# A change to a kernel

A Trainium2 kernel in raw Bass. Each change is traced through the code before it is run; then its result is given, and at the end why.

## The inputs

From the reference program:

~~~python
kernel_name = 'mk_conv_preact_d4_conv_nhwc128_r2_472845'
~~~

The reference program's inputs, by name, type and shape:

~~~text
x: float32 [1, 192, 192, 64]
L0_conv_mask: float32 [1, 192, 192]
L0_conv_ln1_w: float32 [64]
L0_conv_ln1_b: float32 [64]
L0_conv_Wl: float32 [64, 64]
L0_conv_Wr: float32 [64, 64]
L0_conv_Wlg: float32 [64, 64]
L0_conv_Wrg: float32 [64, 64]
L0_conv_Wog: float32 [64, 64]
L0_conv_ln2_w: float32 [64]
L0_conv_ln2_b: float32 [64]
L0_conv_Wout: float32 [64, 64]
L1_conv_mask: float32 [1, 192, 192]
L1_conv_ln_in_w: float32 [64]
L1_conv_ln_in_b: float32 [64]
L1_conv_w_a_p: float32 [64, 64]
L1_conv_b_a_p: float32 [64]
L1_conv_w_a_g: float32 [64, 64]
L1_conv_b_a_g: float32 [64]
L1_conv_w_b_p: float32 [64, 64]
L1_conv_b_b_p: float32 [64]
L1_conv_w_b_g: float32 [64, 64]
L1_conv_b_b_g: float32 [64]
L1_conv_w_g: float32 [64, 64]
L1_conv_b_g: float32 [64]
L1_conv_ln_out_w: float32 [64]
L1_conv_ln_out_b: float32 [64]
L1_conv_w_o: float32 [64, 64]
L1_conv_b_o: float32 [64]
L2_conv_norm_a: float32 [64]
L2_conv_norm_b: float32 [64]
L2_conv_Wl: float32 [64, 64]
L2_conv_bl: float32 [64]
L2_conv_Wr: float32 [64, 64]
L2_conv_br: float32 [64]
L2_conv_Wlg: float32 [64, 64]
L2_conv_blg: float32 [64]
L2_conv_Wrg: float32 [64, 64]
L2_conv_brg: float32 [64]
L2_conv_Wog: float32 [64, 64]
L2_conv_bog: float32 [64]
L2_conv_on_a: float32 [64]
L2_conv_on_b: float32 [64]
L2_conv_Wo: float32 [64, 64]
L2_conv_bo: float32 [64]
L3_conv_mask: bool [1, 192]
L3_conv_W_lr: float32 [64, 256]
L3_conv_W_gate: float32 [64, 64]
L3_conv_ln_w: float32 [64]
L3_conv_ln_b: float32 [64]
L3_conv_W_out: float32 [64, 64]
~~~

## The kernel

This version passes the check below. Parts that the changes do not touch are left out, as marked.

~~~python
from contextlib import ExitStack
import concourse.bass as bass
from concourse import mybir
F32 = mybir.dt.float32
BF16 = mybir.dt.bfloat16
U8 = mybir.dt.uint8
ALU = mybir.AluOpType
ACT = mybir.ActivationFunctionType
P = 128
C = 64
N = 192
HALF = N // 2
ROWS = 2
TILE = ROWS * N
TILES = HALF // ROWS
TAIL = N - P
COLS = 3 * C
RING = 4
TURNS = TILES // RING
PAIRS = RING // 2
PIECES = 6
SUBS = ROWS * TILES
GROUP = 4
GROUPS = C // GROUP
CHUNKS = TILE // P
LAYERS = 4
GN_EPS = 1e-5
LN_EPS = 1e-5
LN_W, LN_B, GATE_B, LN2_W, LN2_B, OUT_B, NCOL = 0, 1, 2, 3, 4, 5, 6
K_CENTRE, K_GROUP, K_IDENT, K_SEL, NCONST = 0, 128, 256, 384, 386
HAS_LN = (True, True, True, False)
IN_PARTS = (False, True, True, True)
HAS_MASK = (True, True, False, True)
GATE_FIRST = (True, False, True, False)
T_SCALE = (1.0, 1.0, 1.0 / N, 1.0)
def build_triangle_layers(nc, x_in, params, consts, mask3_k, mask3_row, x_out):
    scratch = nc.dram_tensor("x_scratch", [TILES, P, TILE], F32).ap()
    gate_dram = nc.dram_tensor("gate_scratch", [TILES, P, TILE], F32).ap()
    t_f32 = nc.dram_tensor("t_scratch", [C, N * N], F32).ap()
    t_bf16 = nc.dram_tensor("t_scratch_bf16", [C, N * N], BF16).ap()
    with ExitStack() as ctx:
        def sb(name, shape, dt=F32):
            return ctx.enter_context(nc.sbuf_tensor(name, shape, dt))
        def sem(name):
            return ctx.enter_context(nc.semaphore(name))
        def sems(name, n=RING):
            return [sem(f"{name}{i}") for i in range(n)]
# ... lines 48 to 56 left out
        act_out = sb("act_out", [P, 2, TILE])
# ... lines 58 to 68 left out
        out_bias = sb("out_bias", [P, 2])
        mask = sb("mask", [P, 2, N])
        mask_k8 = sb("mask_k8", [P, 2], U8)
        mask_k = sb("mask_k", [P, 2])
        mask_row8 = sb("mask_row8", [P, N], U8)
        k = sb("k", [P, NCONST])
        centre_bf = sb("centre_bf", [P, P], BF16)
        w_centre = sb("w_centre", [P, P])
        half_col = sb("half_col", [P, 2 * CHUNKS])
# ... lines 78 to 83 left out
        ps = ctx.enter_context(nc.psum_tensor("ps", [P, 8, 512], F32))
# ... lines 85 to 88 left out
        k_centre = k[:, K_CENTRE:K_CENTRE + P]
        k_group = k[:, K_GROUP:K_GROUP + P]
        k_ident = k[:, K_IDENT:K_IDENT + P]
        k_sel = k[:, K_SEL:K_SEL + 2]
        gn_mean, gn_dev, gn_q, gn_ve, gn_a, gn_b, gn_cb = (gn[:, i:i + 1] for i in range(7))
        x_loaded = sems("x_loaded", PIECES)
        in_loaded, gate_stored = sems("in_loaded"), sems("gate_stored")
        t_loaded, res_loaded, gate_loaded, new_stored = (
            sems(name, PAIRS) for name in ("t_loaded", "res_loaded", "gate_loaded", "new_stored"))
        planes_stored = sems("planes_stored", 2)
        consts_loaded, params_loaded, turned_stored = sem("consts_loaded"), sem("params_loaded"), sem("turned_stored")
        consts_ready, shift_ready, bias_mm, params_chain, params_ready = (
            sem("consts_ready"), sem("shift_ready"), sem("bias_mm"), sem("params_chain"), sem("params_ready"))
        mask_ready = sem("mask_ready")
        stats_done, gn_dve, gn_pe, gn_pool = sem("stats_done"), sem("gn_dve"), sem("gn_pe"), sem("gn_pool")
        a_z, a_cen, a_sq, a_var, a_ve, a_rstd, a_rb, a_bc, a_xn = (
            sem("a_" + s) for s in ("z", "cen", "sq", "var", "ve", "rstd", "rb", "bc", "xn"))
        a_hi, a_lo = sem("a_hi"), sem("a_lo")
        a_gate_mm, a_gate, a_proj, a_sig, a_masked, a_free = (
            sem("a_" + s) for s in ("gate_mm", "gate", "proj", "sig", "masked", "free"))
        b1_mm, b1_main, b1_tail = sem("b1_mm"), sem("b1_main"), sem("b1_tail")
        b2_z, b2_cen, b2_sq, b2_var, b2_std, b2_rstd, b2_rb, b2_bc, b2_zn = (
            sem("b2_" + s) for s in ("z", "cen", "sq", "var", "std", "rstd", "rb", "bc", "zn"))
        b2_aff, b2_val, b2_out, b2_gated, b2_new, b2_stat, b2_turned = (
            sem("b2_" + s) for s in ("aff", "val", "out", "gated", "new", "stat", "turned"))
        def x_src(l):
            return x_in if l == 0 else scratch
        def x_dst(l):
            return x_out if l == LAYERS - 1 else scratch
        def lr_view(l):
            flat = lr[:, :].bitcast(BF16)[:, 0:COLS * N] if l == 0 else lr[:, :]
            return flat.rearrange("p (c r) -> p c r", r=N)
        turned = lr[:, 0:N * HALF].rearrange("p (j i) -> p j i", i=HALF)
        x_all = lr[:, COLS * N // 2:].rearrange("p (t f) -> p t f", f=TILE)
        def t_dram(l):
            return t_bf16 if l == 0 else t_f32
        def t_tiles(l, n):
            return t_dram(l).rearrange("c (h t f) -> h c t f", h=2, f=TILE)[:, :, bass.ds(n, 2), :]
        def two_tiles(dram, n):
            return dram.rearrange("t p f -> p t f")[:, bass.ds(n, 2), :]
        def t_slots(l, s, count=1):
            if l == 0:
                return in_ring[:, s:s + count, :].bitcast(BF16)[:, :, 0:TILE]
            return in_ring[:, s:s + count, :]
        def plane_out(l, g):
            main = in_ring[:, 2 * g:2 * g + 2, :].rearrange("p a b -> p (a b)")
            tail = cen[:, g, :]
            if l == 0:
                main, tail = main.bitcast(BF16)[:, 0:GROUP * N], tail.bitcast(BF16)[:, 0:2 * N]
            return main.rearrange("p (d q) -> p d q", q=N), tail.rearrange("p (d q) -> p d q", q=N)
        def in_count(l):
            return 16 * TURNS * (l - 1)
        n_params = [4 + HAS_LN[l] + (1 if l < 2 else (2 if HAS_MASK[l] else 0)) for l in range(LAYERS)]
        def params_count(l):
            return 16 * sum(n_params[:l + 1])
        def gated_before(l):
            return sum(TILES for m in range(l) if not GATE_FIRST[m])
        def val_before(l):
            return sum(TILES for m in range(l) if GATE_FIRST[m])
        def parts_before(l):
            return sum(TILES for m in range(l) if IN_PARTS[m])
        def masked_before(l):
            return sum(SUBS for m in range(l) if HAS_MASK[m])
        def slot_free(eng, semaphore, value):
            if not (isinstance(value, int) and value <= 0):
                eng.wait_ge(semaphore, value)
        def over_tiles(eng, step, reach=RING):
            last = TURNS - reach // RING
            for s in range(RING):
                step(s, 0, s, TILES - 1 - s)
            with eng.Fori(1, last) as i:
                for s in range(RING):
                    step(i * RING + s, i, s, reach)
            for n in range(last * RING, TILES):
                step(n, n // RING, n % RING, TILES - 1 - n)
        block = ctx.enter_context(nc.Block())
        @block.sync
        def _(sp):
            sp.dma_start(k[:, :], consts).then_inc(consts_loaded, 16)
            def load_params(l):
                pr = params[l]
# ... lines 170 to 174 left out
                sp.dma_start(cols[:, l % 2, :], pr["cols"]).then_inc(params_loaded, 16)
                if "mask" in pr:
                    sp.dma_start(mask[:, :, :], pr["mask"]).then_inc(params_loaded, 16)
                elif HAS_MASK[l]:
                    sp.dma_start(mask_k8[:, :], mask3_k).then_inc(params_loaded, 16)
                    sp.dma_start(mask_row8[:, :], mask3_row).then_inc(params_loaded, 16)
# ... lines 181 to 184 left out
            def phase_a(l):
                src, used = x_src(l), (a_z if HAS_LN[l] else a_xn)
                lead = RING if HAS_LN[l] else 1
                def load(n, s):
                    sp.dma_start(in_ring[:, s, :], src[n, :, :]).then_inc(in_loaded[s], 16)
                def step(n, i, s, ahead):
                    if l and ahead >= RING + lead:
                        sp.wait_ge(used, l * TILES + n + lead + 1)
                        load(n + lead + RING, (s + lead) % RING)
                    sp.wait_ge(a_gate, l * TILES + n + 1)
                    sp.dma_start(gate_dram[n, :, :], gate_ring[:, s, :]).then_inc(gate_stored[s], 16)
                if l:
                    for n in range(RING):
                        load(n, n)
                    for n in range(lead):
                        sp.wait_ge(used, l * TILES + n + 1)
                        load(RING + n, n)
                over_tiles(sp, step, 2 * RING)
            def phase_b1(l):
                dram = t_dram(l).rearrange("(g d) (i j) -> g i d j", d=GROUP, j=N)
                for g in range(GROUPS):
                    main, tail = plane_out(l, g % 2)
                    sp.wait_ge(b1_main, l * GROUPS + g + 1)
                    sp.dma_start(dram[g, 0:P, :, :], main).then_inc(planes_stored[g % 2], 16)
                    sp.wait_ge(b1_tail, l * GROUPS + g + 1)
                    for e in range(2):
                        sp.dma_start(dram[g, P:N, e::2, :], tail[TAIL * e:TAIL * e + TAIL, :, :])\
                            .then_inc(planes_stored[g % 2], 16)
            def phase_b2(l):
                src, dst = x_src(l), x_dst(l)
                for s in range(2):
                    sp.wait_ge(planes_stored[s], (l + 1) * 48 * (GROUPS // 2))
                for s in range(RING):
                    sp.wait_ge(gate_stored[s], (l + 1) * 16 * TURNS)
                def load_t(n, s):
                    for h in range(2):
                        sp.dma_start(t_slots(l, s, 2)[C * h:C * h + C, :, :], t_tiles(l, n)[h, :, :, :])\
                            .then_inc(t_loaded[s // 2], 16)
                def load_gate(n, s):
                    sp.dma_start(gate_ring[:, s:s + 2, :], two_tiles(gate_dram, n)).then_inc(gate_loaded[s // 2], 16)
                def load_res(n, s):
                    sp.dma_start(res_ring[:, s:s + 2, :], two_tiles(src, n)).then_inc(res_loaded[s // 2], 16)
                def gate_used(n):
                    if GATE_FIRST[l]:
                        sp.wait_ge(b2_val, val_before(l) + n + 1)
                    else:
                        sp.wait_ge(b2_gated, gated_before(l) + n + 1)
                for n in range(0, RING, 2):
                    load_t(n, n)
                    load_gate(n, n)
                    load_res(n, n)
                for n in range(0, RING, 2):
                    sp.wait_ge(b2_z, l * TILES + n + 2)
                    load_t(RING + n, n)
                def step(n, i, s, ahead):
                    if s % 2 == 0:
                        return
                    if ahead >= 2 * RING:
                        sp.wait_ge(b2_z, l * TILES + n + RING + 1)
                        load_t(n - 1 + 2 * RING, s - 1)
                    if ahead >= RING:
                        gate_used(n)
                        load_gate(n - 1 + RING, s - 1)
                    sp.wait_ge(b2_new, l * TILES + n + 1)
                    if l != 1:
                        sp.dma_start(two_tiles(dst, n - 1), new_ring[:, s - 1:s + 1, :]).then_inc(new_stored[s // 2], 16)
                    if ahead >= RING:
                        load_res(n - 1 + RING, s - 1)
                over_tiles(sp, step, 2 * RING)
                if l == 1:
                    sp.wait_ge(b2_turned, TILES)
                    for h in range(2):
                        for h2 in range(2):
                            for r in range(ROWS):
                                s_ap = turned[C * h:C * h + C, h2 * HALF + r:(h2 + 1) * HALF:ROWS, :]
                                d_ap = scratch.rearrange("t (h c) (r h2 i) -> h h2 r c t i", h=2, r=ROWS, h2=2)
                                sp.dma_start(d_ap[h2, h, r, :, :, :], s_ap).then_inc(turned_stored, 16)
                    sp.wait_ge(turned_stored, 16 * 8)
                else:
                    stores = sum(1 for m in range(l + 1) if m != 1)
                    for s in range(PAIRS):
                        sp.wait_ge(new_stored[s], stores * 16 * TURNS)
            for l in range(LAYERS):
                phase_a(l)
                sp.wait_ge(a_free, (l + 1) * SUBS + 2)
                if l + 1 < LAYERS:
                    load_params(l + 1)
# ... lines 272 to 274 left out
        def _(pe):
            def params_biases(l):
                pe.wait_ge(params_loaded, params_count(l))
                pe.wait_ge(shift_ready, l + 1)
                if HAS_LN[l]:
                    nc.tensor.matmul(ps[:, 7, 0:512], shift_w[:, :], w_proj, start=True, stop=True)
                nc.tensor.matmul(ps[:, 6, 400:401], w_gate[:, :], shift_col[:, :], start=True, stop=True)
                nc.tensor.matmul(ps[:, 6, 402:403], w_out[:, :], cols[:, l % 2, LN2_B:LN2_B + 1],
                                 start=True, stop=True).then_inc(bias_mm, 1)
            def group_norm(l):
                pe.wait_ge(gn_dve, 7 * l + 1)
                nc.tensor.matmul(ps[:, 6, 0:1], k_group, mv[:, 0:1], start=True, stop=True).then_inc(gn_pe, 1)
                pe.wait_ge(gn_dve, 7 * l + 4)
                nc.tensor.matmul(ps[:, 6, 2:3], k_group, gn_q, start=True, stop=True).then_inc(gn_pe, 1)
                pe.wait_ge(gn_dve, 7 * l + 6)
                nc.tensor.matmul(ps[:, 6, 4:5], k_centre, gn_b, start=True, stop=True).then_inc(gn_pe, 1)
            def phase_a(l):
                base = l * TILES
                ln = HAS_LN[l]
                pe.wait_ge(gn_dve, 7 * (l + 1))
                pe.wait_ge(params_ready, l + 1)
                passes = ((0, 0), (1, 0), (0, 1)) if IN_PARTS[l] else ((0, 0),)
                def moving(part, s):
                    return xn_parts[:, s % 2, part, :] if IN_PARTS[l] else val[:, s % 2, :]
                def gate_weights(part):
                    return w_gate_parts[:, part, :] if IN_PARTS[l] else w_gate[:, :]
                def proj_weights(part, h):
                    return w_parts[:, part, h, :] if IN_PARTS[l] else w_whole[:, h, :]
                def centre(n, i, s):
                    if l:
                        pe.wait_ge(in_loaded[s], in_count(l) + 16 * (i + 1))
                    slot_free(pe, a_sq, base + n - 1)
                    x = in_ring[:, s, :] if l else x_all[:, n, :]
                    nc.tensor.matmul(ps[:, s % 2, 0:TILE], w_centre[:, :], x, start=True, stop=True).then_inc(a_z, 1)
                def variance(n, s):
                    pe.wait_ge(a_sq, base + n + 1)
                    slot_free(pe, a_xn, base + n - 1)
                    for j in range(CHUNKS):
                        mm = nc.tensor.matmul(ps[:, 2, TILE + 2 * j:TILE + 2 * j + 2],
                                              sq[:, s % 2, P * j:P * j + P], k_sel, start=True, stop=True)
                    mm.then_inc(a_var, 1)
                def spread(n, s, newest):
                    pe.wait_ge(a_rb, base + n + 1)
                    pe.wait_ge(a_ve, base + newest + 1)
                    for j in range(CHUNKS):
                        mm = nc.tensor.transpose(ps[:, 2, P * j:P * j + P], rb[:, s % 2, P * j:P * j + P], k_ident)
                    mm.then_inc(a_bc, 1)
                def gate(n, s):
                    if IN_PARTS[l]:
                        pe.wait_ge(a_lo, parts_before(l) + n + 1)
                    else:
                        pe.wait_ge(a_hi, base + n + 1)
                    slot_free(pe, a_gate, base + n)
                    for w, x in passes:
                        mm = nc.tensor.matmul(ps[:, 3, 0:TILE], gate_weights(w), moving(x, s),
                                              start=(w, x) == passes[0], stop=(w, x) == passes[-1])
                    mm.then_inc(a_gate_mm, 1)
                def project(n, s, r):
                    m = ROWS * n + r
                    pe.wait_ge(a_free, l * SUBS + m + 1)
                    banks = [ps[:, 4 + 2 * r + h, 0:2 * COLS].rearrange("p (v c) -> p v c", v=2) for h in range(2)]
                    for w, x in passes:
# ... lines 337 to 341 left out
                    for w, x in passes:
                        start, stop = (w, x) == passes[0], (w, x) == passes[-1]
                        for h in range(2):
                            for e in range(2):
                                mm = nc.tensor.matmul(banks[h][TAIL * e:TAIL * e + TAIL, :, P:COLS],
                                                      moving(x, s)[:, N * r + P:N * r + N],
                                                      proj_weights(w, h)[:, 2 * P + P * e:3 * P + P * e],
                                                      start=start, stop=stop, skip_group_check=True)
                    mm.then_inc(a_proj, 1)
                def step(n, i, s, ahead):
                    gate(n, s)
                    project(n, s, 0)
                    if ln and ahead >= 1:
                        spread(n + 1, (s + 1) % RING, n + min(ahead, 2))
                    if ln and ahead >= 4:
                        centre(n + 4, i + 1, s)
                    project(n, s, 1)
                    if ln and ahead >= 3:
                        variance(n + 3, (s + 3) % RING)
# ... lines 361 to 369 left out
            def phase_b1(l):
                v = lr_view(l)
                pe.wait_ge(a_free, (l + 1) * SUBS + 2)
                def main_lr(d):
                    return v[:, d, :], v[:, C + d, :]
                def tail_lr(d):
                    e = d % 2
                    return (v[TAIL * e:TAIL * e + TAIL, 2 * C + d // 2, :],
                            v[TAIL * e:TAIL * e + TAIL, 2 * C + C // 2 + d // 2, :])
                for g in range(GROUPS):
# ... lines 380 to 382 left out
                    if g >= 2:
                        pe.wait_ge(b1_main, l * GROUPS + g - 1)
                        pe.wait_ge(b1_tail, l * GROUPS + g - 1)
                    for part, first in ((main_lr, True), (tail_lr, False)):
                        for pair in range(2):
                            q = slice(N * pair, N * pair + N)
                            start, stop = first and pair == 0, not first and pair == 1
                            even, odd = GROUP * g + 2 * pair, GROUP * g + 2 * pair + 1
                            for e, d in enumerate((even, odd)):
                                left, right = part(d)
                                nc.tensor.matmul(ps[:, b + e, q], left[:, 0:P], right, start=start, stop=stop,
                                                 skip_group_check=True)
                            for e, d in enumerate((even, odd)):
                                left, right = part(d)
                                mm = nc.tensor.matmul(ps[TAIL * e:TAIL * e + TAIL, b + 2, q], left[:, P:N], right,
                                                      start=start, stop=stop, skip_group_check=True)
                    mm.then_inc(b1_mm, 1)
            def phase_b2(l):
                base = l * TILES
                w_c = centre_bf[:, :] if l == 0 else k_centre
                def centre(n, i, s):
                    pe.wait_ge(t_loaded[s // 2], 32 * (l * TURNS + i + 1))
                    slot_free(pe, b2_sq, base + n - 1)
                    nc.tensor.matmul(ps[:, s % 2, 0:TILE], w_c, t_slots(l, s)[:, 0, :], start=True, stop=True).then_inc(b2_z, 1)
                def variance(n, s):
                    pe.wait_ge(b2_sq, base + n + 1)
                    slot_free(pe, b2_std, base + n - 1)
                    for j in range(CHUNKS):
                        mm = nc.tensor.matmul(ps[:, 6 + s % 2, 2 * j:2 * j + 2],
                                              sq[:, s % 2, P * j:P * j + P], k_sel, start=True, stop=True)
                    mm.then_inc(b2_var, 1)
                def spread(n, s):
                    pe.wait_ge(b2_rb, base + n + 1)
                    slot_free(pe, b2_zn, base + n - 1)
                    for j in range(CHUNKS):
                        mm = nc.tensor.transpose(ps[:, 2 + s % 2, P * j:P * j + P], rb[:, s % 2, P * j:P * j + P],
                                                 k_ident)
                    mm.then_inc(b2_bc, 1)
                def out(n, s):
                    if GATE_FIRST[l]:
                        pe.wait_ge(b2_val, val_before(l) + n + 1)
                    else:
                        pe.wait_ge(b2_zn, base + n + 1)
                    if GATE_FIRST[l]:
                        slot_free(pe, b2_new, base + n - 1)
                    else:
                        slot_free(pe, b2_gated, gated_before(l) + n - 1)
                    nc.tensor.matmul(ps[:, 4 + s % 2, 0:TILE], w_out_s[:, l % 2, :],
                                     (val if GATE_FIRST[l] else xn)[:, s % 2, :], start=True, stop=True)\
                        .then_inc(b2_out, 1)
                lead = 0 if GATE_FIRST[l] else 1
                def step(n, i, s, ahead):
                    if ahead >= 3:
                        variance(n + 3, (s + 3) % RING)
                    if ahead >= 4:
                        centre(n + 4, i + 1, s)
                    if ahead >= 2:
                        spread(n + 2, (s + 2) % RING)
                    if ahead >= lead:
                        out(n + lead, (s + lead) % RING)
                if l + 1 < LAYERS:
                    pe.wait_ge(params_ready, l + 2)
                for n in range(4):
                    centre(n, 0, n)
                for n in range(3):
                    variance(n, n)
                for n in range(2):
                    spread(n, n)
                if lead:
                    out(0, 0)
                over_tiles(pe, step)
            pe.wait_ge(consts_ready, 1)
            params_biases(0)
            group_norm(0)
            for l in range(LAYERS):
                phase_a(l)
                phase_b1(l)
                phase_b2(l)
                if l + 1 < LAYERS:
                    group_norm(l + 1)
        @block.scalar
        def _(act):
            def phase_a(l):
                base = l * TILES
                ln = HAS_LN[l]
                act.wait_ge(gn_dve, 7 * (l + 1))
                act.wait_ge(params_ready, l + 1)
                def centred(n, s):
                    act.wait_ge(a_z, base + n + 1)
                    slot_free(act, a_xn, base + n - RING + 1)
                    slot_free(act, a_var, base + n - 1)
                    nc.scalar.activation(cen[:, s, :], ps[:, s % 2, 0:TILE], ACT.Identity, bias=gn_cb)\
                        .then_inc(a_cen, 1)
                    nc.scalar.activation(sq[:, s % 2, :], ps[:, s % 2, 0:TILE], ACT.Square, bias=gn_cb)\
                        .then_inc(a_sq, 1)
                def spread(n, s):
                    act.wait_ge(a_rstd, base + n + 1)
                    slot_free(act, a_bc, base + n - 1)
                    nc.scalar.activation(rb[:, s % 2, :].rearrange("p (a c) -> p a c", c=C),
                                         rstd[:, s % 2, :].rearrange("p (a o) -> p a o", o=1)
                                         .broadcast_to([P, 2 * CHUNKS, C]), ACT.Copy).then_inc(a_rb, 1)
                def plain(n, i, s):
                    act.wait_ge(in_loaded[s], in_count(l) + 16 * (i + 1))
                    slot_free(act, a_lo, parts_before(l) + n - 1)
                    nc.scalar.activation(xn[:, s % 2, :], in_ring[:, s, :], ACT.Identity, bias=gn_b, scale=gn_a)\
                        .then_inc(a_xn, 1)
                def gate(n, i, s):
                    act.wait_ge(a_gate_mm, base + n + 1)
                    slot_free(act, gate_stored[s], 16 * (l * TURNS + i))
                    nc.scalar.activation(gate_ring[:, s, :], ps[:, 3, 0:TILE], ACT.Sigmoid, bias=gate_bias[:, 0:1])\
                        .then_inc(a_gate, 1)
                def sigmoids(n, s, r):
                    m = ROWS * n + r
                    act.wait_ge(a_proj, l * SUBS + m + 1)
                    act.wait_ge(a_free, l * SUBS + m + 1)
                    nc.scalar.activation(act_out[:, r, :].rearrange("p (h c) -> p h c", h=2),
                                         ps[:, 4 + 2 * r:6 + 2 * r, COLS:2 * COLS], ACT.Sigmoid).then_inc(a_sig, 1)
                def high(n, s):
                    act.wait_ge(a_xn, base + n + 1)
                    slot_free(act, a_proj, l * SUBS + ROWS * (n - 1))
                    out = xn_parts[:, s % 2, 0, :] if IN_PARTS[l] else val[:, s % 2, :]
                    nc.scalar.activation(out, xn[:, s % 2, :], ACT.Copy, bias=1.0 if ln else 0.0).then_inc(a_hi, 1)
                def step(n, i, s, ahead):
                    gate(n, i, s)
                    if not ln and ahead >= 1:
                        plain(n + 1, i + (s + 1) // RING, (s + 1) % RING)
                    if ln and ahead >= 2:
                        spread(n + 2, (s + 2) % RING)
                    sigmoids(n, s, 0)
                    if ahead >= 1:
                        high(n + 1, (s + 1) % RING)
                    if ln and ahead >= 4:
                        centred(n + 4, s)
                    sigmoids(n, s, 1)
                if ln:
                    centred(0, 0)
                    centred(1, 1)
                    spread(0, 0)
                    centred(2, 2)
                    spread(1, 1)
                    centred(3, 3)
                    high(0, 0)
                else:
                    plain(0, 0, 0)
                    high(0, 0)
                over_tiles(act, step)
            def phase_b1(l):
                for g in range(GROUPS):
                    main, _ = plane_out(l, g % 2)
                    act.wait_ge(b1_mm, l * GROUPS + g + 1)
                    if g >= 2:
                        act.wait_ge(planes_stored[g % 2], 48 * (l * (GROUPS // 2) + g // 2))
                    b = 3 * (g % 2)
                    nc.scalar.activation(main.rearrange("p (a e) q -> p e a q", e=2),
                                         ps[:, b:b + 2, 0:2 * N].rearrange("p e (a q) -> p e a q", q=N),
                                         ACT.Copy).then_inc(b1_main, 1)
            def phase_b2(l):
                base = l * TILES
                def centred(n, s):
                    act.wait_ge(b2_z, base + n + 1)
                    slot_free(act, b2_zn, base + n - RING + 1)
                    slot_free(act, b2_var, base + n - 1)
                    nc.scalar.activation(cen[:, s, :], ps[:, s % 2, 0:TILE], ACT.Copy, scale=T_SCALE[l])\
                        .then_inc(b2_cen, 1)
                    nc.scalar.activation(sq[:, s % 2, :], ps[:, s % 2, 0:TILE], ACT.Square, scale=T_SCALE[l])\
                        .then_inc(b2_sq, 1)
                def deviation(n, s):
                    act.wait_ge(b2_var, base + n + 1)
                    slot_free(act, b2_rstd, base + n - 1)
                    nc.scalar.activation(ve[:, s % 2, :], ps[:, 6 + s % 2, 0:2 * CHUNKS], ACT.Sqrt,
                                         bias=eps_col[:, :]).then_inc(b2_std, 1)
                def spread(n, s):
                    act.wait_ge(b2_rstd, base + n + 1)
                    slot_free(act, b2_bc, base + n - 1)
                    nc.scalar.activation(rb[:, s % 2, :].rearrange("p (a c) -> p a c", c=C),
                                         rstd[:, s % 2, :].rearrange("p (a o) -> p a o", o=1)
                                         .broadcast_to([P, 2 * CHUNKS, C]), ACT.Copy).then_inc(b2_rb, 1)
                def affine(n, s):
                    act.wait_ge(b2_zn, base + n + 1)
                    slot_free(act, b2_val, val_before(l) + n - 1)
                    nc.scalar.activation(act_out[:, s % 2, :], xn[:, s % 2, :], ACT.Identity,
                                         bias=cols[:, l % 2, LN2_B:LN2_B + 1],
                                         scale=cols[:, l % 2, LN2_W:LN2_W + 1]).then_inc(b2_aff, 1)
                def turn(n, s):
                    act.wait_ge(b2_new, base + n + 1)
                    nc.scalar.activation(turned[:, :, bass.ds(ROWS * n, ROWS)].rearrange("p j i -> p i j"),
                                         new_ring[:, s, :].rearrange("p (r j) -> p r j", r=ROWS),
                                         ACT.Copy).then_inc(b2_turned, 1)
                def step(n, i, s, ahead):
                    if ahead >= 2:
                        spread(n + 2, (s + 2) % RING)
                    if GATE_FIRST[l] and ahead >= 1:
                        affine(n + 1, (s + 1) % RING)
                    if ahead >= 3:
                        deviation(n + 3, (s + 3) % RING)
                    if l == 1 and not (isinstance(n, int) and n == 0):
                        turn(n - 1, (s - 1) % RING)
                    if ahead >= 4:
                        centred(n + 4, s)
                for n in range(4):
                    centred(n, n)
                    if n:
                        deviation(n - 1, n - 1)
                    if n >= 2:
                        spread(n - 2, n - 2)
                if GATE_FIRST[l]:
                    affine(0, 0)
                over_tiles(act, step)
                if l == 1:
                    turn(TILES - 1, RING - 1)
# ... lines 593 to 597 left out
        def _(dve):
# ... lines 599 to 602 left out
            nc.vector.memset(eps_col[:, :], LN_EPS)
            nc.vector.tensor_copy(centre_bf[:, :], k_centre).then_inc(consts_ready, 1)
            chain = [0]
            def params_scaled(l):
                c = cols[:, l % 2, :]
                def link(ins):
                    chain[0] += 1
                    ins.then_inc(params_chain, 1)
                    dve.wait_ge(params_chain, chain[0])
                dve.wait_ge(params_loaded, params_count(l))
# ... lines 613 to 631 left out
                if IN_PARTS[l]:
                    if not IN_PARTS[l - 1]:
                        for h in range(2):
                            nc.vector.memset(w_parts[C - C * h:2 * C - C * h, :, h, :], 0.0)
# ... lines 636 to 640 left out
                    link(nc.vector.tensor_tensor(w_gate_parts[:, 1, :], w_gate[:, :], w_gate_parts[:, 0, :],
                                                 ALU.subtract))
                if HAS_MASK[l] and l >= 2:
                    nc.vector.tensor_copy(mask_k[:, :], mask_k8[:, :]).then_inc(mask_ready, 1)
                    dve.wait_ge(mask_ready, 1)
                    for t in range(2):
                        nc.vector.tensor_scalar(mask[:, t, :], mask_row8[:, :], mask_k[:, t:t + 1], None, ALU.mult)
                if GATE_FIRST[l]:
                    nc.vector.tensor_copy(out_bias[:, l % 2:l % 2 + 1], c[:, OUT_B:OUT_B + 1])
                    nc.vector.tensor_copy(w_out_s[:, l % 2, :], w_out[:, :]).then_inc(params_ready, 1)
                else:
                    nc.vector.tensor_tensor(out_bias[:, l % 2:l % 2 + 1], ps[:, 6, 402:403], c[:, OUT_B:OUT_B + 1], ALU.add)
                    nc.vector.tensor_scalar(w_out_s[:, l % 2, :], w_out[:, :], c[:, LN2_W:LN2_W + 1], None,
                                            ALU.mult).then_inc(params_ready, 1)
            def group_norm(l):
                b = 7 * l
                dve.wait_ge(stats_done, (l + 1) * TILES)
                nc.vector.bn_aggr(mv[:, :], stats[:, :, :].rearrange("p t s -> p (t s)")).then_inc(gn_dve, 1)
                dve.wait_ge(gn_pe, 3 * l + 1)
                nc.vector.tensor_copy(gn_mean, ps[:, 6, 0:1]).then_inc(gn_dve, 1)
                dve.wait_ge(gn_dve, b + 2)
                nc.vector.tensor_tensor(gn_dev, mv[:, 0:1], gn_mean, ALU.subtract).then_inc(gn_dve, 1)
                dve.wait_ge(gn_dve, b + 3)
                nc.vector.scalar_tensor_tensor(gn_q, gn_dev, gn_dev, mv[:, 1:2], ALU.mult, ALU.add).then_inc(gn_dve, 1)
                dve.wait_ge(gn_pe, 3 * l + 2)
                nc.vector.tensor_scalar(gn_ve, ps[:, 6, 2:3], GN_EPS, None, ALU.add).then_inc(gn_dve, 1)
                dve.wait_ge(gn_pool, l + 1)
                nc.vector.tensor_scalar(gn_b, gn_mean, gn_a, -1.0, ALU.mult, ALU.mult).then_inc(gn_dve, 1)
                nc.vector.tensor_scalar(w_centre[:, :], k_centre, gn_a, None, ALU.mult)
                dve.wait_ge(gn_pe, 3 * l + 3)
                nc.vector.tensor_copy(gn_cb, ps[:, 6, 4:5]).then_inc(gn_dve, 1)
            def phase_a(l):
                base = l * TILES
                ln = HAS_LN[l]
                out4 = lr_view(l).rearrange("p c (h r) -> p h c r", h=2)
                if l:
                    dve.wait_ge(b1_mm, l * GROUPS)
                if l == 2:
                    dve.wait_ge(turned_stored, 16 * 8)
                def var_eps(n, s):
                    dve.wait_ge(a_var, base + n + 1)
                    slot_free(dve, a_rstd, base + n - 1)
                    nc.vector.tensor_scalar(ve[:, s % 2, :], ps[:, 2, TILE:TILE + 2 * CHUNKS], LN_EPS, None,
                                            ALU.add).then_inc(a_ve, 1)
                def normalise(n, s):
                    dve.wait_ge(a_bc, base + n + 1)
                    dve.wait_ge(a_cen, base + n + 1)
                    if IN_PARTS[l]:
                        slot_free(dve, a_lo, parts_before(l) + n - 1)
                    else:
                        slot_free(dve, a_hi, base + n - 1)
                    nc.vector.tensor_tensor(xn[:, s % 2, :], ps[:, 2, 0:TILE], cen[:, s, :], ALU.mult)\
                        .then_inc(a_xn, 1)
                def low(n, s):
                    dve.wait_ge(a_hi, base + n + 1)
                    nc.vector.scalar_tensor_tensor(xn_parts[:, s % 2, 1, :], xn[:, s % 2, :], 1.0 if ln else 0.0,
                                                   xn_parts[:, s % 2, 0, :], ALU.add, ALU.subtract).then_inc(a_lo, 1)
                def glu(n, r):
                    m = ROWS * n + r
                    if HAS_MASK[l]:
                        dve.wait_ge(a_masked, masked_before(l) + m + 1)
                    else:
                        dve.wait_ge(a_sig, l * SUBS + m + 1)
                    nc.vector.tensor_tensor(out4[:, :, :, m], ps[:, 4 + 2 * r:6 + 2 * r, 0:COLS],
                                            act_out[:, r, :].rearrange("p (h c) -> p h c", h=2),
                                            ALU.mult).then_inc(a_free, 1)
                def step(n, i, s, ahead):
                    if ln and ahead >= 2:
                        var_eps(n + 2, (s + 2) % RING)
                    if not (isinstance(n, int) and n == 0):
                        glu(n - 1, 1)
                    if ln and ahead >= 1:
                        normalise(n + 1, (s + 1) % RING)
                    if IN_PARTS[l] and ahead >= 1:
                        low(n + 1, (s + 1) % RING)
                    glu(n, 0)
                if ln:
                    var_eps(0, 0)
                    var_eps(1, 1)
                    normalise(0, 0)
                if IN_PARTS[l]:
                    low(0, 0)
                over_tiles(dve, step)
                glu(TILES - 1, 1)
            def phase_b1(l):
                for g in range(GROUPS):
                    if g == GROUPS // 2 and l + 1 < LAYERS:
                        params_scaled(l + 1)
                    _, tail = plane_out(l, g % 2)
                    dve.wait_ge(b1_mm, l * GROUPS + g + 1)
                    if g >= 2:
                        dve.wait_ge(planes_stored[g % 2], 48 * (l * (GROUPS // 2) + g // 2))
                    nc.vector.tensor_copy(tail, ps[:, 3 * (g % 2) + 2, 0:2 * N].rearrange("p (a q) -> p a q", q=N))\
                        .then_inc(b1_tail, 1)
            def phase_b2(l):
                base = l * TILES
                def inverse(n, s):
                    dve.wait_ge(b2_std, base + n + 1)
                    slot_free(dve, b2_rb, base + n - 1)
                    nc.vector.reciprocal(rstd[:, s % 2, :], ve[:, s % 2, :]).then_inc(b2_rstd, 1)
                def normalise(n, s):
                    dve.wait_ge(b2_bc, base + n + 1)
                    dve.wait_ge(b2_cen, base + n + 1)
                    if GATE_FIRST[l]:
                        slot_free(dve, b2_aff, val_before(l) + n - 1)
                    else:
                        slot_free(dve, b2_out, base + n - 1)
                    nc.vector.tensor_tensor(xn[:, s % 2, :], ps[:, 2 + s % 2, 0:TILE], cen[:, s, :], ALU.mult)\
                        .then_inc(b2_zn, 1)
                def finish(n, i, s):
                    bias = out_bias[:, l % 2:l % 2 + 1]
                    dve.wait_ge(b2_out, base + n + 1)
                    if GATE_FIRST[l]:
                        dve.wait_ge(res_loaded[s // 2], 16 * (l * TURNS + i + 1))
                        slot_free(dve, new_stored[s // 2], 16 * (l // 2 * TURNS + i))
                        nc.vector.scalar_tensor_tensor(new_ring[:, s, :], ps[:, 4 + s % 2, 0:TILE], bias,
                                                       res_ring[:, s, :], ALU.add, ALU.add).then_inc(b2_new, 1)
                    else:
                        dve.wait_ge(gate_loaded[s // 2], 16 * (l * TURNS + i + 1))
                        slot_free(dve, b2_new, base + n - 1)
                        nc.vector.scalar_tensor_tensor(val[:, s % 2, :], ps[:, 4 + s % 2, 0:TILE], bias,
                                                       gate_ring[:, s, :], ALU.add, ALU.mult).then_inc(b2_gated, 1)
                def statistics(n, s):
                    dve.wait_ge(b2_new, base + n + 1)
                    nc.vector.bn_stats(stats[:, n, :], new_ring[:, s, :]).then_inc(stats_done, 1)
                lead = 0 if GATE_FIRST[l] else 1
                def step(n, i, s, ahead):
                    if ahead >= 3:
                        inverse(n + 3, (s + 3) % RING)
                    if ahead >= 2:
                        normalise(n + 2, (s + 2) % RING)
                    if not (isinstance(n, int) and n == 0) and l + 1 < LAYERS:
                        statistics(n - 1, (s - 1) % RING)
                    if ahead >= lead:
                        finish(n + lead, i + (s + lead) // RING, (s + lead) % RING)
                for n in range(3):
                    inverse(n, n)
                    if n:
                        normalise(n - 1, n - 1)
                if lead:
                    finish(0, 0, 0)
                over_tiles(dve, step)
                if l + 1 < LAYERS:
                    statistics(TILES - 1, RING - 1)
# ... lines 785 to 789 left out
            group_norm(0)
            for l in range(LAYERS):
                phase_a(l)
                phase_b1(l)
                phase_b2(l)
                if l + 1 < LAYERS:
                    group_norm(l + 1)
        @block.gpsimd
        def _(pool):
            half_set = sem("half_set")
            nc.gpsimd.memset(half_col[:, :], -0.5).then_inc(half_set, 1)
            pool.wait_ge(half_set, 1)
            def group_norm(l):
                pool.wait_ge(gn_dve, 7 * l + 5)
                nc.gpsimd.tensor_tensor(gn_a, gn_ve, half_col[:, 0:1], ALU.pow).then_inc(gn_pool, 1)
            def phase_a(l):
                base = l * TILES
                ln = HAS_LN[l]
                mask4 = mask[:, :, :].rearrange("p t (h r) -> p t h r", h=2)
                pool.wait_ge(params_ready, l + 1)
                def inverse(n, s):
                    pool.wait_ge(a_ve, base + n + 1)
                    slot_free(pool, a_rb, base + n - 1)
                    nc.gpsimd.tensor_tensor(rstd[:, s % 2, :], ve[:, s % 2, :], half_col[:, :], ALU.pow)\
                        .then_inc(a_rstd, 1)
                def masked(n, r):
                    m = ROWS * n + r
                    pool.wait_ge(a_sig, l * SUBS + m + 1)
                    sig = act_out[:, r, :].rearrange("p (h c) -> p h c", h=2)
                    for t, (lo, hi) in enumerate(((0, P), (P, COLS))):
                        row = mask4[:, t, :, m].rearrange("p (h o) -> p h o", o=1).broadcast_to([P, 2, hi - lo])
                        ins = nc.gpsimd.tensor_tensor(sig[:, :, lo:hi], sig[:, :, lo:hi], row, ALU.mult)
                    ins.then_inc(a_masked, 1)
                def step(n, i, s, ahead):
                    if HAS_MASK[l] and not (isinstance(n, int) and n == 0):
                        masked(n - 1, 1)
                    if ln and ahead >= 2:
                        inverse(n + 2, (s + 2) % RING)
                    if HAS_MASK[l]:
                        masked(n, 0)
                if ln:
                    inverse(0, 0)
                    inverse(1, 1)
                over_tiles(pool, step)
                if HAS_MASK[l]:
                    masked(TILES - 1, 1)
            def phase_b2(l):
                base = l * TILES
                def gated(n, i, s):
                    pool.wait_ge(b2_aff, val_before(l) + n + 1)
                    pool.wait_ge(gate_loaded[s // 2], 16 * (l * TURNS + i + 1))
                    slot_free(pool, b2_out, base + n - 1)
                    nc.gpsimd.tensor_tensor(val[:, s % 2, :], act_out[:, s % 2, :], gate_ring[:, s, :], ALU.mult)\
                        .then_inc(b2_val, 1)
                def residual(n, i, s):
                    pool.wait_ge(b2_gated, gated_before(l) + n + 1)
                    pool.wait_ge(res_loaded[s // 2], 16 * (l * TURNS + i + 1))
                    if l == 1:
                        slot_free(pool, b2_turned, n - RING + 1)
                        slot_free(pool, stats_done, (l + 1) * TILES + n - RING + 1)
                    else:
                        pool.wait_ge(new_stored[s // 2], 16 * (2 * TURNS + i))
                    nc.gpsimd.tensor_tensor(new_ring[:, s, :], val[:, s % 2, :], res_ring[:, s, :], ALU.add)\
                        .then_inc(b2_new, 1)
                def step(n, i, s, ahead):
                    if not GATE_FIRST[l]:
                        residual(n, i, s)
                    elif ahead >= 1:
                        gated(n + 1, i + (s + 1) // RING, (s + 1) % RING)
                if GATE_FIRST[l]:
                    gated(0, 0, 0)
                over_tiles(pool, step)
            group_norm(0)
            for l in range(LAYERS):
# ... lines 864 to 867 left out
def shape_constants():
    import numpy as np
    k = np.zeros((P, NCONST), np.float32)
    part = np.arange(P)
    same_half = part[:, None] // C == part[None, :] // C
    k[:, K_CENTRE:K_CENTRE + P] = np.eye(P) - same_half / C
    k[:, K_GROUP:K_GROUP + P] = (part[:, None] % C // 2 == part[None, :] % C // 2) / 4
    k[:, K_IDENT:K_IDENT + P] = np.eye(P)
    for h in range(2):
        k[C * h:C * h + C, K_SEL + h] = 1 / C
    return k
def kernel(**inputs):
# ... lines 880 to 883 left out
    def to_tiles(x):
        return np.ascontiguousarray(x.reshape(2, TILES, ROWS, N, C).transpose(1, 0, 4, 2, 3)).reshape(TILES, P, TILE)
    def blocks(w):
        out = np.zeros((P, P), np.float32)
        out[:C, :C] = w
        out[C:, C:] = w
        return out
    def params(l, left, right, left_g, right_g, gate, out, bias, ln, ln2, gate_b, out_b):
        values, gates = np.concatenate([left, right], 1), np.concatenate([left_g, right_g], 1)
        tails = [[np.concatenate([a[..., e::2], b[..., e::2]], -1) for a, b in ((left, right), (left_g, right_g))]
                 for e in range(2)]
        proj = np.concatenate([values, gates] + tails[0] + tails[1], 1)
        bl, br, blg, brg = bias
        proj_bias = np.concatenate([bl, br, blg, brg] + [b[e::2] for e in range(2) for b in bias])
        ln_w, ln_b = ln
        columns = np.stack([ln_w, ln_b, gate_b, ln2[0], ln2[1], out_b], 1)
        return {"w_proj": np.concatenate([proj, proj], 0), "proj_bias": np.stack([proj_bias] * P),
                "w_gate": blocks(gate), "w_out": blocks(out),
                "cols": np.concatenate([columns, columns], 0)}
    def mask_tiles(m):
        mt = m.reshape(N, N).T
        return np.stack([mt[:P], np.concatenate([mt[P:], mt[P:]], 0)], 1)
# ... lines 906 to 919 left out
    layers[0]["mask"] = mask_tiles(a["mask"])
    layers[1]["mask"] = mask_tiles(b["mask"])
# ... lines 922 to 926 left out
    def dram_in(name, array):
        arrays[name] = np.ascontiguousarray(array)
        return nc.dram_tensor(name, array.shape, mybir.dt.from_np(array.dtype), kind="ExternalInput").ap()
# ... lines 930 to 934 left out
    out_ap = nc.dram_tensor("out", (TILES, P, TILE), F32, kind="ExternalOutput").ap()
# ... lines 936 to 940 left out
~~~

## The check

Each version is built for the chip and then run in the instruction-level simulator with its race detector on. The run must end, and the outputs must be finite and agree with the reference within bounds. A version can fail by a data race, a semaphore race, a deadlock, NaN or inf, wrong values, a read of memory that it has not written, or a refusal by the build. The simulator fills memory that was never written with NaN and refuses most reads of bytes that still belong to an earlier tile.

## Change 1, to the kernel above

~~~diff
--- before.py
+++ after.py
@@ -104,8 +104,8 @@
         a_z, a_cen, a_sq, a_var, a_ve, a_rstd, a_rb, a_bc, a_xn = (
             sem("a_" + s) for s in ("z", "cen", "sq", "var", "ve", "rstd", "rb", "bc", "xn"))
         a_hi, a_lo = sem("a_hi"), sem("a_lo")
-        a_gate_mm, a_gate, a_proj, a_sig, a_masked, a_free = (
-            sem("a_" + s) for s in ("gate_mm", "gate", "proj", "sig", "masked", "free"))
+        a_gate_mm, a_gate, a_proj, a_sig, a_free = (
+            sem("a_" + s) for s in ("gate_mm", "gate", "proj", "sig", "free"))
         b1_mm, b1_main, b1_tail = sem("b1_mm"), sem("b1_main"), sem("b1_tail")
         b2_z, b2_cen, b2_sq, b2_var, b2_std, b2_rstd, b2_rb, b2_bc, b2_zn = (
             sem("b2_" + s) for s in ("z", "cen", "sq", "var", "std", "rstd", "rb", "bc", "zn"))
@@ -147,8 +147,6 @@
             return sum(TILES for m in range(l) if GATE_FIRST[m])
         def parts_before(l):
             return sum(TILES for m in range(l) if IN_PARTS[m])
-        def masked_before(l):
-            return sum(SUBS for m in range(l) if HAS_MASK[m])
         def slot_free(eng, semaphore, value):
             if not (isinstance(value, int) and value <= 0):
                 eng.wait_ge(semaphore, value)
@@ -430,6 +428,9 @@
                     nc.tensor.matmul(ps[:, 4 + s % 2, 0:TILE], w_out_s[:, l % 2, :],
                                      (val if GATE_FIRST[l] else xn)[:, s % 2, :], start=True, stop=True)\
                         .then_inc(b2_out, 1)
+                def keep_clock(count):
+                    for _ in range(count):
+                        nc.tensor.matmul(ps[:, 4, 0:P], centre_bf[:, :], centre_bf[:, :], start=True, stop=True)
                 lead = 0 if GATE_FIRST[l] else 1
                 def step(n, i, s, ahead):
                     if ahead >= 3:
@@ -442,12 +443,17 @@
                         out(n + lead, (s + lead) % RING)
                 if l + 1 < LAYERS:
                     pe.wait_ge(params_ready, l + 2)
+                pe.wait_ge(b1_main, (l + 1) * GROUPS)
+                keep_clock(48)
                 for n in range(4):
                     centre(n, 0, n)
+                keep_clock(6)
                 for n in range(3):
                     variance(n, n)
+                    keep_clock(6)
                 for n in range(2):
                     spread(n, n)
+                    keep_clock(6)
                 if lead:
                     out(0, 0)
                 over_tiles(pe, step)
@@ -506,14 +512,14 @@
                     gate(n, i, s)
                     if not ln and ahead >= 1:
                         plain(n + 1, i + (s + 1) // RING, (s + 1) % RING)
-                    if ln and ahead >= 2:
-                        spread(n + 2, (s + 2) % RING)
                     sigmoids(n, s, 0)
                     if ahead >= 1:
                         high(n + 1, (s + 1) % RING)
                     if ln and ahead >= 4:
                         centred(n + 4, s)
                     sigmoids(n, s, 1)
+                    if ln and ahead >= 2:
+                        spread(n + 2, (s + 2) % RING)
                 if ln:
                     centred(0, 0)
                     centred(1, 1)
@@ -673,6 +679,7 @@
                 base = l * TILES
                 ln = HAS_LN[l]
                 out4 = lr_view(l).rearrange("p c (h r) -> p h c r", h=2)
+                mask4 = mask[:, :, :].rearrange("p t (h r) -> p t h r", h=2)
                 if l:
                     dve.wait_ge(b1_mm, l * GROUPS)
                 if l == 2:
@@ -697,13 +704,18 @@
                                                    xn_parts[:, s % 2, 0, :], ALU.add, ALU.subtract).then_inc(a_lo, 1)
                 def glu(n, r):
                     m = ROWS * n + r
+                    dve.wait_ge(a_sig, l * SUBS + m + 1)
+                    sig = act_out[:, r, :].rearrange("p (h c) -> p h c", h=2)
                     if HAS_MASK[l]:
-                        dve.wait_ge(a_masked, masked_before(l) + m + 1)
+                        for h in range(2):
+                            for t, (lo, hi) in enumerate(((0, P), (P, COLS))):
+                                ins = nc.vector.scalar_tensor_tensor(
+                                    out4[:, h, lo:hi, m], ps[:, 4 + 2 * r + h, lo:hi], mask4[:, t, h, bass.ds(m, 1)],
+                                    sig[:, h, lo:hi], ALU.mult, ALU.mult)
+                        ins.then_inc(a_free, 1)
                     else:
-                        dve.wait_ge(a_sig, l * SUBS + m + 1)
-                    nc.vector.tensor_tensor(out4[:, :, :, m], ps[:, 4 + 2 * r:6 + 2 * r, 0:COLS],
-                                            act_out[:, r, :].rearrange("p (h c) -> p h c", h=2),
-                                            ALU.mult).then_inc(a_free, 1)
+                        nc.vector.tensor_tensor(out4[:, :, :, m], ps[:, 4 + 2 * r:6 + 2 * r, 0:COLS], sig,
+                                                ALU.mult).then_inc(a_free, 1)
                 def step(n, i, s, ahead):
                     if ln and ahead >= 2:
                         var_eps(n + 2, (s + 2) % RING)
@@ -805,34 +817,18 @@
             def phase_a(l):
                 base = l * TILES
                 ln = HAS_LN[l]
-                mask4 = mask[:, :, :].rearrange("p t (h r) -> p t h r", h=2)
-                pool.wait_ge(params_ready, l + 1)
                 def inverse(n, s):
                     pool.wait_ge(a_ve, base + n + 1)
                     slot_free(pool, a_rb, base + n - 1)
                     nc.gpsimd.tensor_tensor(rstd[:, s % 2, :], ve[:, s % 2, :], half_col[:, :], ALU.pow)\
                         .then_inc(a_rstd, 1)
-                def masked(n, r):
-                    m = ROWS * n + r
-                    pool.wait_ge(a_sig, l * SUBS + m + 1)
-                    sig = act_out[:, r, :].rearrange("p (h c) -> p h c", h=2)
-                    for t, (lo, hi) in enumerate(((0, P), (P, COLS))):
-                        row = mask4[:, t, :, m].rearrange("p (h o) -> p h o", o=1).broadcast_to([P, 2, hi - lo])
-                        ins = nc.gpsimd.tensor_tensor(sig[:, :, lo:hi], sig[:, :, lo:hi], row, ALU.mult)
-                    ins.then_inc(a_masked, 1)
                 def step(n, i, s, ahead):
-                    if HAS_MASK[l] and not (isinstance(n, int) and n == 0):
-                        masked(n - 1, 1)
-                    if ln and ahead >= 2:
+                    if ahead >= 2:
                         inverse(n + 2, (s + 2) % RING)
-                    if HAS_MASK[l]:
-                        masked(n, 0)
                 if ln:
                     inverse(0, 0)
                     inverse(1, 1)
-                over_tiles(pool, step)
-                if HAS_MASK[l]:
-                    masked(TILES - 1, 1)
+                    over_tiles(pool, step)
             def phase_b2(l):
                 base = l * TILES
                 def gated(n, i, s):
~~~

### Trace

1. Hunks in order.
 - Semaphore `a_masked` is dropped, with its helper `masked_before`.
 - PE phase_b2 gains `keep_clock`: matmuls into `ps[:, 4, 0:P]` from `centre_bf`, without increments. It also gains `pe.wait_ge(b1_main, (l + 1) * GROUPS)`.
 - ACT phase_a moves `spread(n + 2)` from before `sigmoids(n, s, 0)` to the end of the step.
 - DVE phase_a gains `mask4`. `glu` waits on `a_sig` and, in masked layers, issues four `scalar_tensor_tensor` with a mask column as scalar.
 - Pool phase_a loses `masked` and the wait on `params_ready`; its loop runs only under `ln`.

2. Removed names. `a_masked` had one incrementer, `masked`, and one waiter, `glu`; both are gone. `masked_before` was used only in `glu`. Parts of project and phase_a are left out; no printed line still uses either name.

3. `keep_clock` and bank 4. Who may still be using bank 4? In phase_b1, b = 3*(g%2), so g=15 fills banks 3, 4 and 5. ACT reads `ps[:, b:b + 2]`, banks 3 and 4, and increments `b1_main`; DVE reads bank 5. At l=0 PE waits for b1_main >= 16, the increment of g=15, so the last bank 4 read is complete. At l=3 the value is 64, again the sixteenth of that layer. DVE may still be reading bank 5, a different bank. Phase_a's readers of bank 4 finished before phase_b1, by `pe.wait_ge(a_free, (l + 1) * SUBS + 2)`. The write is ordered after every earlier reader.

4. Do later readers meet `keep_clock` data? All calls precede `over_tiles(pe, step)` and `out(0, 0)`. The first `out` writes bank 4, columns 0:384, with `start=True`, which clears the bank's written bits and overwrites columns 0:128. The Trainium skill's tensor engine page states that matmuls complete in program order, so b2_out=base+1 follows all filler writes. DVE `finish` waits on that. Banks 0 to 3 and 6 to 7 hold the live values of centre, spread and variance, and the fillers touch none of them.

5. Operands: `centre_bf` is [128,128] bf16, both operands equal in dtype, output fp32 [128,128] in one bank. Its writer is the `tensor_copy` that increments `consts_ready`, and PE waits for 1 before everything. It is never rewritten in the printed lines.

6. Can the new PE wait hang? ACT main of g waits on `b1_mm` and on `planes_stored`, which sync raises after `b1_main` and `b1_tail` of g-2. DVE's tails from g=8 on come after `params_scaled(l + 1)`, whose bias matmuls are PE work in phase_b1 (partly left out). None of these needs PE phase_b2. The wait ends.

7. ACT reorder, middle trip n=20 in an ln layer, counts relative to base. ACT order: gate(20), sigmoids(20,0), high(21), centred(24), sigmoids(20,1), spread(22).
 - high(21) needs a_xn 22, DVE normalise(21), which needs a_bc 22, PE spread(21) in PE step 20. That needs a_rb 22, ACT spread(21), now at the end of ACT step 19, already passed. It also needs a_ve 23: var_eps(22), first in DVE step 20, needing a_var 23 from PE step 19 variance(22), needing a_sq 23 from ACT step 18.
 - centred(24) needs a_z 25 from PE step 20, issued before project(20,1); its slot waits are a_xn 21 and a_var 23, both from step 19.
 - sigmoids(20,1) needs project(20,1), which needs glu(19,1), in DVE step 20 right after var_eps(22). That needs only sigmoids(19,1).
 - spread(22) needs a_rstd 23: Pool inverse(22), from a_ve 23 and a_rb 21. Its slot wait is a_bc 21, PE step 19.
 Every dependence points to something earlier; no cycle appears.

8. First trip n=0: the prologue issues spread(0) and spread(1), so high(1) finds a_rb 2 without the moved call. PE step 0 spread(1) waits for a_ve 3, supplied by var_eps(2) opening DVE step 0. Last trips: step 45 has ahead=2 and issues spread(47); high(47) is in step 46. Steps 46 and 47 issue no spread. Does PE variance(n+3) stay served? It needs a_sq n+4 from ACT step n-1 and a_xn n+2 from normalise(n+1), behind glu(n-1,1), which needs ACT step n-1 only.

9. Buffers under the move: rb slot s%2 is rewritten for n+2 only after a_bc n+1, the transposes of n. rstd slot n+2 is rewritten after a_rb n+1. Both guards travel with their calls, so the later ACT position removes no ordering.

10. The new `glu` maths. The old code made sig*mask and then ps*sig. The new one is (ps*mask)*sig, equal up to rounding. `out4[:, h, lo:hi, m]`, `ps[:, 4 + 2 * r + h, lo:hi]` and `sig[:, h, lo:hi]` are each [128,128] or [128,64]. `mask4[:, t, h, bass.ds(m, 1)]` is [128,1]: t=0 for 0:128, t=1 for 128:192, h the row half, as `row` had. At n=20, r=1, m=41, h=1 reads bank 7 and mask row 96+41=137.

11. Legality: one PSUM tensor input, one SBUF tensor input, a float32 SBUF pointer scalar; output SBUF, bf16 at l=0. All start at partition 0, so the vector page's quadrant hang rule is not met. The scalar's offset comes from a register inside the Fori; the Trainium skill does not say anything against that, and `out4[..., m]` already uses the same index on this engine.

12. Who makes the mask visible to DVE? For l=0 and 1 a DMA writes it under `params_loaded`, and DVE passes `dve.wait_ge(params_loaded, params_count(l))` in params_scaled; params_count(0)=16*6 is the full sum. For l=3 DVE itself writes `mask` in params_scaled(3). Is the read-after-write covered, given the stale-scalar warning on the vector page? group_norm(3) lies between, with `dve.wait_ge(gn_dve, b + 2)` on DVE increments issued after the mask writes. That covers it.

13. Overwriting the mask: `load_params(1)` waits for a_free >= 98, which includes glu m=95 of layer 0. The increment sits on the fourth instruction, the last mask reader on an in-order engine. Its other three precede it. The same increment releases act_out[:, r] and banks 4+2r to ACT and PE. `glu`'s a_sig wait covers the ACT write of `sig` and ACT's read of the same banks.

14. Pool without its removed waits. inverse(0) waits for a_ve base+1, which needs PE variance and ACT centred of the new layer, both after the old layer's rstd readers on ACT. The mask was its reason for `params_ready`. In b2, gated waits for `b2_aff`, behind PE's b2 spread and so behind phase_a's readers of `val`. residual waits for `b2_gated`. In layer 3 Pool goes straight to residual, held by b2_gated >= 49 and new_stored >= 384. Reads of gate_ring and res_ring have their own load waits.

15. Weighing. No fault was found. The riskiest new access is the bank 4 filler write, closed by `pe.wait_ge(b1_main, (l + 1) * GROUPS)`; next is DVE's scalar read of `mask` in layer 3, closed by the gn_dve waits. The residual doubt is the register-indexed pointer scalar in the builder. The forecast is a pass.

Verdict before the run: it passes the check (chance of passing: 88 in 100).

### Result

The version passed the check.

## Why change 1 passed

A near version failed with a data race:

~~~text
PsumBankConflict: PSUM bank conflict (core 0): Activation READ(ps) and the earlier PE WRITE(ps) both use PSUM bank 4, partitions 0-31, and nothing orders them: the earlier instruction is PE instruction #1245 and engine Activation is only synchronized with PE instructions through #1225.
Prior Instruction I-2107 :  PE Matmult out=[dt.float32@ps_set+2048:[[4096, 128], [1, 128]]] in=[dt.bfloat16@centre_bf_set:[[128, 128], [1, 128]], dt.bfloat16@centre_bf_set:[[128, 128], [1, 128]]] start_tensor_calc=True stop_tensor_calc=True tile_size=(128, 128) tile_position=(0, 0) 
[cut]
~~~

From that version to this one:

~~~diff
--- before.py
+++ after.py
@@ -444,4 +444,5 @@
                 if l + 1 < LAYERS:
                     pe.wait_ge(params_ready, l + 2)
+                pe.wait_ge(b1_main, (l + 1) * GROUPS)
                 keep_clock(48)
                 for n in range(4):
~~~

The likeliest place to break is bank 4 at the turn from phase_b1 to phase_b2. For g=15, `b = 3 * (g % 2)` is 3, so ACT's `ps[:, b:b + 2, 0:2 * N]` reads banks 3 and 4. PE then runs `keep_clock(48)`, which writes `ps[:, 4, 0:P]`. `params_ready` cannot order the two: DVE begins `params_scaled(l + 1)` at g=8, and in the last layer's phase_b2 PE does not wait on it at all. `pe.wait_ge(b1_main, (l + 1) * GROUPS)` does: it needs 16, 32, 48, 64 in turn, each raised by ACT's g=15 copy.

The near version lacks only that line. Its message names an Activation read against a PE matmul with `centre_bf` for both inputs, on bank 4; only `keep_clock` has those operands. The ACT read is likely the g=15 copy, since the message does not print its operands.

The message states the rule: two engines on one PSUM bank and partitions must be ordered. The PSUM page says the same per bank and 32-partition quadrant, and reports a hardware error and wrong data on trn2; this pair on a chip is not run. The kernel before the change has no filler. Its first bank 4 write in phase_b2 is `out`, behind `t_loaded`, whose loads sync issues only after `planes_stored`.

The trace in hindsight. The forecast was right. Step 3 decided it: it named banks 3, 4 and 5 for g=15 and closed the bank 4 question with the `b1_main` wait, the very line that the near version lacks. Steps 6, 12 and 13 lean partly on left-out lines: the bias matmuls inside PE phase_b1, the call of `params_scaled(0)`, and the two extra counts of `a_free`. The pass settles the doubt of step 11 for the build and the simulator: the register-indexed scalar `mask4[:, t, h, bass.ds(m, 1)]` is accepted. It also shows no deadlock there from the moved ACT `spread`. The chip is not run.

To carry over. When filler matmuls are put at the start of a phase, list which engine last reads the PSUM bank they write, and check that PE waits on the increment of that last read or of a later compute instruction of that engine, or on something issued only behind a wait for such an increment, not merely on some other semaphore raised midway through the earlier phase.
